# A change to a kernel

A Trainium2 kernel in raw Bass. Each change is traced through the code before it is run; then its result is given, and at the end why.

## The inputs

From the reference program:

~~~python
kernel_name = 'mk_recurrent_d2_jaxref_r8_b9d7a4'
~~~

The reference program's inputs, by name, type and shape:

~~~text
L0_attn_x: float32 [2, 1024, 256]
L0_attn_Wq: float32 [2048, 256]
L0_attn_Wk: float32 [512, 256]
L0_attn_Wv: float32 [512, 256]
L0_attn_Wo: float32 [256, 2048]
L0_ffn_gate_weight: float32 [8, 256]
L0_ffn_gate_up_weights: float32 [8, 352, 256]
L0_ffn_down_weights: float32 [8, 256, 176]
L0_ffn_shared_gate_up: float32 [704, 256]
L0_ffn_shared_down: float32 [256, 352]
L1_attn_W_in: float32 [8224, 256]
L1_attn_W_out: float32 [256, 2048]
L1_attn_gamma: float32 [2048]
L1_attn_beta: float32 [2048]
L1_attn_D: float32 [32, 64]
L1_ffn_wq_gate: int32 [704, 256]
L1_ffn_s_gate: float32 [704]
L1_ffn_wq_up: int32 [704, 256]
L1_ffn_s_up: float32 [704]
L1_ffn_wq_down: int32 [256, 704]
L1_ffn_s_down: float32 [256]
~~~

## The kernel

This version passes the check below. Parts that the changes do not touch are left out, as marked.

~~~python
from contextlib import ExitStack
import numpy as np
import concourse.bass as bass
from concourse import mybir
P = 128
F32 = mybir.dt.float32
F32R = mybir.dt.float32r
I32 = mybir.dt.int32
ALU = mybir.AluOpType
ACT = mybir.ActivationFunctionType
AX = mybir.AxisListType
B = 2
T = 1024
DM = 256
KT = DM // P
NC = T // P
HALF = 512
INNER = 2048
NT = INNER // P
KVH, REP = 4, 4
ROT = REP + 1
# ... lines 22 to 25 left out
NF0 = 14
# ... lines 27 to 30 left out
NF1 = 6
NF = NF0 + NF1
FW = KT * 2 * P + DM
HP = 16
XZBC = 4 * P
YSLOTS = 3
# ... lines 37 to 39 left out
SH = 32
LN_EPS = 1e-5
# ... lines 42 to 50 stand in the diff
def split_ssm(b, h):
    return b * (PARTS * KVH + HP) + PARTS * KVH + h
def expert_rows(tile):
    f, rows = tile * P, []
    while f < tile * P + P:
        end = min((f // FE + 1) * FE, tile * P + P)
        rows.append((f // FE, f - tile * P, end - tile * P))
# ... lines 58 to 63 stand in the diff
    def done(self, n):
        return n + 1 + self.credit
    def free(self, n, depth):
        return n + 1 + self.credit - depth
def build(nc, a):
    with ExitStack() as ctx:
        events = {}
        def event(name, owner, credit=16):
            e = Event(ctx.enter_context(nc.semaphore(name)), credit)
            events.setdefault(owner, []).append(e)
            return e
        def sem(name):
            return ctx.enter_context(nc.semaphore(name))
        def fixed(name, shape, dt=F32):
            return ctx.enter_context(nc.sbuf_tensor(name, shape, dt))
        x_res = fixed("x_res", [P, NC, DM])
        gate = fixed("gate", [P, NC, DM])
        xnT = [fixed(f"xnT_{s}", [P, KT, T], F32R) for s in ("hi", "lo")]
        ident4 = fixed("ident4", [P, HALF])
        causal = fixed("causal", [P, P])
        earlier = fixed("earlier", [P, NE * NE])
        w_out = fixed("w_out", [P, NT, DM])
        w_raw = fixed("w_raw", [P, KT * QKV])
        s_dn = fixed("s_dn", [P, DM])
        s_gu = fixed("s_gu", [P, NF1, 2])
# ... lines 89 to 94 stand in the diff
        ln_sd = fixed("ln_sd", [P, NC, 1])
        ln_rs = fixed("ln_rs", [P, NC, 1])
        eps = fixed("eps", [P, 1])
# ... lines 98 to 109 left out
            def shared(name, shape, dt=F32):
                return made.enter_context(nc.sbuf_tensor(name, shape, dt))
            return made, shared
        done, shared = group()
        fw_raw = shared("fw_raw", [P, 2, FW])
        done.close()
        done, shared = group()
# ... lines 117 to 121 left out
        done, shared = group()
# ... lines 123 to 125 left out
        done, shared = group()
        yt = shared("yt", [P, HP, T])
        done.close()
        done, shared = group()
# ... lines 130 to 146 left out
        done, shared = group()
# ... lines 148 to 161 left out
        done, shared = group()
# ... lines 163 to 181 left out
        done, shared = group()
        dec_e = shared("dec_e", [SH, T])
        dec_t = shared("dec_t", [SH, T])
        dec_s = shared("dec_s", [SH, T])
        dec_p = shared("dec_p", [SH, T])
        dec_w = shared("dec_w", [SH, T])
# ... lines 188 to 198 stand in the diff
        shared("below", [P, (max(att_early_end, ssm_early_end, out0_end) - nc.sbuf_base) // 4])
        fw = [[shared(f"fw_{s}0", [P, FW], F32R) for s in ("hi", "lo")], fw1]
        done.close()
        done, shared = group()
# ... lines 203 to 207 left out
        ps = ctx.enter_context(nc.psum_tensor("ps", [P, 8, 512], F32))
# ... lines 209 to 214 left out
        w_out_in = sem("w_out_in")
# ... lines 216 to 222 left out
        own_dve, own_act, a_clear = sem("own_dve"), sem("own_act"), sem("att_state_clear")
        rin_step, in_step, s_prep = sem("den_step"), sem("inner_ln_step"), sem("dec_prefix_step")
# ... lines 225 to 229 left out
        ln_hi, ln_lo = event("ln_hi", "act"), event("ln_lo", "dve")
# ... lines 231 to 235 left out
        f_gu, f_silu, f_comb = event("f_gu", "pe"), event("f_silu", "act"), event("f_comb", "pool")
        f_hid, f_hi, f_lo = event("f_hid", "dve"), event("f_hi", "act"), event("f_lo", "dve")
        f_dn, f_sum = event("f_dn", "pe"), event("f_sum", "dve")
# ... lines 239 to 243 left out
        a_nd, a_out = event("a_nd", "pe"), event("a_out", "act")
        s_loga, s_dec = event("s_loga", "pe"), event("s_dec", "act")
# ... lines 246 to 249 left out
        s_pz, s_z = event("s_pz", "pe"), event("s_z", "act")
        s_sc, s_mt, s_up, s_st = event("s_sc", "pe"), event("s_mt", "dve"), event("s_up", "pe"), event("s_st", "dve")
# ... lines 252 to 258 stand in the diff
        p_shift, p_base, p_gate = event("p_shift", "act"), event("p_base", "pool"), event("p_gate", "act")
        p_sg, p_res = event("p_sg", "dve"), event("p_res", "dve")
# ... lines 261 to 265 left out
        def end_phase(eng, b, phase):
            eng.drain().then_inc(phase_end, 1)
            eng.wait_ge(phase_end, 4 * (b * PHASES + phase + 1))
        block = ctx.enter_context(nc.Block())
        @block.sync
        def _(sp):
# ... lines 272 to 287 left out
            for b in range(0, B):
# ... lines 289 to 315 left out
                sp.dma_start(dec_dram[1], dec_p[:]).then_inc(dec_out, 16)
                sp.wait_ge(suffix_step, SUFFIX * (b + 1))
                sp.dma_start(dec_dram[2], dec_w[:]).then_inc(dec_out, 16)
                sp.wait_ge(dec_out, 48 * (b + 1))
                for h in range(HP):
                    n = b * HP + h
# ... lines 322 to 328 stand in the diff
                        toks = slice(hf * HALF, (hf + 1) * HALF)
                        sp.wait_ge(s_scan.sem, s_scan.done(2 * u - 1))
                        sp.dma_start(dec[:], dec_dram[0, 2 * h:2 * h + 2, toks].partition_broadcast(P)).then_inc(dec_in, 16)
                        sp.wait_ge(s_bw.sem, s_bw.done(u - 1))
# ... lines 333 to 346 left out
        def _(pool):
# ... lines 348 to 351 left out
            for b in range(0, B):
                def weights_lo(k, part):
                    n = b * NF + k
                    cols, hi, lo = ((slice(0, KT * 2 * P), f_wgh, f_wgl), (slice(KT * 2 * P, FW), f_wdh, f_wdl))[part]
# ... lines 356 to 382 left out
                def att_rotate(n, hf, r):
                    step, k = (2 * n + hf) * ROT + r, (hf * ROT + r) % 2
# ... lines 385 to 401 left out
                att_rotate(b * KVH, 1, 0)
# ... lines 403 to 410 stand in the diff
                    pool.wait_ge(f_hid.sem, f_hid.done(2 * (b * NF + NF0)))
                    nc.gpsimd.memset(w[:, :, P - 1:P], 1.0)
                    nc.gpsimd.tensor_copy(w[:, :, 0:P - 1], dec_t[:].rearrange("p (c t) -> p c t", t=P)[:, :, 1:P]).then_inc(suffix_step, 1)
                    for k in range(SUFFIX - 1):
                        reach = 1 << k
                        pool.wait_ge(f_hid.sem, f_hid.done(2 * (b * NF + NF0) + 1 + k))
# ... lines 417 to 443 left out
                for c in range(NC):
                    n = b * NC + c
                    pool.wait_ge(p_shift.sem, p_shift.done(n))
                    nc.gpsimd.tensor_tensor(shift[:, c % 2, :], shift[:, c % 2, :], affine[:, 1, :], ALU.add).then_inc(p_base.sem, 1)
                    pool.wait_ge(p_base.sem, p_base.done(3 * n))
# ... lines 449 to 455 stand in the diff
            def three_passes(out, left, right):
                steps = [(k, l, r) for k in range(KT) for l, r in SPLITS]
# ... lines 458 to 476 stand in the diff
                                      lambda r, kk: xnT[r][:, kk, hf * HALF:(hf + 1) * HALF])
# ... lines 478 to 484 stand in the diff
                pe.wait_ge(f_hi.sem, f_hi.done(u))
                pe.wait_ge(f_lo.sem, f_lo.done(u))
                for j in range(4):
                    c = 4 * hf + j
                    for x, (l, r) in enumerate(SPLITS):
                        mm = nc.tensor.matmul(ps[:, 4 + c // 2, (c % 2) * DM:(c % 2 + 1) * DM], hidT[l][0:rows, hf, j * P:(j + 1) * P],
                                              fw[k % 2][r][0:rows, KT * 2 * P:FW], start=(first and x == 0 and c % 2 == 0),
# ... lines 492 to 520 stand in the diff
                    pe.wait_ge(affine_sum, 2 * NT)
                    pe.wait_ge(s_mt.sem, s_mt.done(2 * last + 1))
# ... lines 523 to 525 left out
                pe.wait_ge(s_btok.sem, s_btok.done(last))
# ... lines 527 to 553 left out
                            mm.then_inc(p_stat.sem, 1)
# ... lines 555 to 561 stand in the diff
                                      lambda r, k: xnT[r][:, k, hf * HALF:(hf + 1) * HALF])
# ... lines 563 to 680 left out
                att_head(KVH - 1, True)
# ... lines 682 to 700 stand in the diff
                def project(bank, part, u):
                    hf, w = u % 2, u // 2 % 2
                    return three_passes(ps[:, bank, :], lambda l, k: w_in[w][l][:, k, part * P:(part + 1) * P],
                                        lambda r, k: xnT[r][:, k, hf * HALF:(hf + 1) * HALF])
                def turn(bank, src):
                    for j in range(4):
                        mm = nc.tensor.transpose(ps[:, bank, j * P:(j + 1) * P], src[:, j * P:(j + 1) * P], ident4[:, 0:P])
                    return mm
# ... lines 709 to 759 left out
                def unit_from_states(u):
                    pe.wait_ge(s_cp.sem, s_cp.done(u))
                    for j in range(4):
# ... lines 763 to 766 left out
                        mm = nc.tensor.matmul(ps[:, 6, j * P:(j + 1) * P], ssm_state[:, c - 1, :], cTp[:, j * P:(j + 1) * P], start=False, stop=True,
                                              skip_group_check=True)
# ... lines 769 to 797 left out
                unit_updates(u)
# ... lines 799 to 805 stand in the diff
            def split_hi(hi, raw):
                nc.scalar.activation(hi, raw, ACT.Copy).then_inc(w_hi.sem, 1)
# ... lines 808 to 869 stand in the diff
                        act.wait_ge(s_pz.sem, s_pz.done(2 * HP * (b + 1) - 1))
                    nc.scalar.activation(wo[0][:, t, :], w_out[:, t, :], ACT.Copy).then_inc(p_wh.sem, 1)
                def y_hi(hf, t):
                    n = (2 * b + hf) * NT + t
                    act.wait_ge(p_mm.sem, p_mm.done(n - YSLOTS))
                    act.wait_ge(s_out.sem, s_out.done(2 * (b * HP + t) + hf))
                    nc.scalar.activation(ys[0][:, n % YSLOTS, :], yt[:, t, hf * HALF:(hf + 1) * HALF], ACT.Copy,
                                         scale=gamma_beta[:, t, 0:1]).then_inc(p_yh.sem, 1)
# ... lines 878 to 889 left out
                last = 2 * HP * (b + 1) - 1
# ... lines 891 to 914 left out
            nc.scalar.activation(w_dec[0][:].rearrange("p k c -> p (k c)"), gate[:, 1, :], ACT.Copy).then_inc(init_step, 1)
            for b in range(0, B):
# ... lines 917 to 923 stand in the diff
                end_phase(act, b, 0)
                act.wait_ge(rt_mm.sem, rt_mm.done(b))
                nc.scalar.activation(rt_T[:].rearrange("p (h t) -> p h t", h=2), ps[0:NE, 2:4, :], ACT.Copy).then_inc(rt_copy.sem, 1)
                silu(b, 0, 0)
                act.wait_ge(rt_dve.sem, rt_dve.done(b * 9 + 2))
                nc.scalar.activation(rt_l[:], rt_l[:], ACT.Exp).then_inc(rt_exp.sem, 1)
# ... lines 930 to 955 left out
                def rope_act(n, hf, r):
                    step, k = (2 * n + hf) * ROT + r, (hf * ROT + r) % 2
# ... lines 958 to 1021 left out
                    att_head(i, False)
# ... lines 1023 to 1033 stand in the diff
                    split_hi(w_in[w][0][:], w_raw[:, 0:KT * XZBC].rearrange("p (k c) -> p k c", k=KT))
# ... lines 1035 to 1047 stand in the diff
                    act.wait_ge(s_px.sem, s_px.done(u))
                    act.wait_ge(s_yg.sem, s_yg.done(u - 2))
                    nc.scalar.activation(xT[:, u % 2, :], ps[:, 2, :], ACT.Copy).then_inc(s_x.sem, 1)
# ... lines 1051 to 1102 left out
                btok_copy(u0)
# ... lines 1104 to 1110 stand in the diff
            def chunk(t, c):
                return t[:, bass.ds(c, 1), :].rearrange("p a d -> p (a d)")
            def ln_stats(n, c, slot, before):
                dve.wait_ge(ln_var.sem, ln_var.done(before))
                nc.vector.bn_stats(ln_st[:, slot, :], chunk(x_res, c)).then_inc(ln_stat.sem, 1)
            def ln_variance(n, slot, before):
                dve.wait_ge(ln_stat.sem, ln_stat.done(n))
                dve.wait_ge(ln_xn.sem, ln_xn.done(before))
                nc.vector.bn_aggr(ln_mv[:, slot, :], ln_st[:, slot, :]).then_inc(ln_var.sem, 1)
            def ln_root(n, slot):
                dve.wait_ge(ln_std.sem, ln_std.done(n))
                nc.vector.reciprocal(ln_rs[:, slot, :], ln_sd[:, slot, :]).then_inc(ln_rstd.sem, 1)
            def ln_norm(n, c, slot, s):
                dve.wait_ge(ln_rstd.sem, ln_rstd.done(n))
# ... lines 1125 to 1146 stand in the diff
                    ins = nc.vector.scalar_tensor_tensor(hidT[1][0:rows, hf, :], hid[0:rows, hf, :], scale, hidT[0][0:rows, hf, :],
                                                         ALU.mult, ALU.subtract)
                ins.then_inc(f_lo.sem, 1)
            def weights_lo1(b, k, part):
                n = b * NF + NF0 + k
                cols, hi, lo = ((slice(0, KT * 2 * P), f_wgh, f_wgl), (slice(KT * 2 * P, FW), f_wdh, f_wdl))[part]
                dve.wait_ge(hi.sem, hi.done(n))
                nc.vector.scalar_tensor_tensor(fw[k % 2][1][:, cols], fw_raw[:, k % 2, cols].bitcast(I32), ZERO_POINT, fw[k % 2][0][:, cols],
                                               ALU.subtract, ALU.subtract).then_inc(lo.sem, 1)
            def ffn0_unit(b, u):
                k, hf = u // 2, u % 2
                n = 2 * (b * NF + k) + hf
                if k < SHARED_TILES:
                    hidden(b, k, hf, f_silu, n)
# ... lines 1161 to 1194 stand in the diff
                        dve.wait_ge(s_sc.sem, s_sc.done(2 * HP * (b + 1) - 1))
                    dve.wait_ge(p_wh.sem, p_wh.done(b * NT + t))
                    nc.vector.tensor_tensor(wo[1][:, t, :], w_out[:, t, :], wo[0][:, t, :], ALU.subtract).then_inc(p_wl.sem, 1)
                def y_low(hf, t):
                    n = (2 * b + hf) * NT + t
                    dve.wait_ge(p_yh.sem, p_yh.done(n))
                    dve.wait_ge(p_mm.sem, p_mm.done(n - YSLOTS))
                    nc.vector.scalar_tensor_tensor(ys[1][:, n % YSLOTS, :], yt[:, t, hf * HALF:(hf + 1) * HALF], gamma_beta[:, t, 0:1],
                                                   ys[0][:, n % YSLOTS, :], ALU.mult, ALU.subtract).then_inc(p_yl.sem, 1)
                def step(k, ins):
                    ins.then_inc(in_step, 1)
                    dve.wait_ge(in_step, 6 * b + k)
# ... lines 1207 to 1218 left out
                def add_gated(c):
                    n = b * NC + c
                    dve.wait_ge(p_mm.sem, p_mm.done((2 * b + c // 4) * NT + NT - 1))
                    dve.wait_ge(p_gate.sem, p_gate.done(n))
                    dve.wait_ge(p_res.sem, p_res.done(n - 2))
                    nc.vector.tensor_tensor(sg1[:, c % 2], ps[:, c, 0:DM], chunk(gate, c), ALU.mult).then_inc(p_sg.sem, 1)
                    dve.wait_ge(p_sg.sem, p_sg.done(n))
                    dve.wait_ge(p_base.sem, p_base.done(3 * n + 2))
                    nc.vector.tensor_tensor(chunk(x_res, c), sg1[:, c % 2], chunk(x_res, c), ALU.add).then_inc(p_res.sem, 1)
# ... lines 1228 to 1248 left out
            for b in range(0, B):
                n0 = b * 2 * NC
# ... lines 1251 to 1256 left out
                ln_variance(n0 + NC - 1, NC - 1, n0 - 1)
                for c in range(NC):
# ... lines 1259 to 1267 stand in the diff
                def routed(k, ins):
# ... lines 1269 to 1322 left out
                def att_next_state(n, c):
# ... lines 1324 to 1331 left out
                    nc.vector.tensor_tensor(nxt, ps[:, 6, 0:P + 1], att_state[:, c % 2, :], ALU.add).then_inc(a_st.sem, 1)
                def att_head(i, last):
                    n = b * KVH + i
                    for hf in range(2):
# ... lines 1336 to 1341 stand in the diff
                        att_next_state(n, c)
# ... lines 1343 to 1360 left out
                        if q_ahead:
# ... lines 1362 to 1367 stand in the diff
                    feature(b * KVH, 0, r - 1)
                feature(b * KVH, 0, REP)
# ... lines 1370 to 1372 left out
                for i in range(0, KVH - 1):
# ... lines 1374 to 1398 stand in the diff
                    dve.wait_ge(s_dec.sem, s_dec.done(b))
# ... lines 1400 to 1432 left out
                def unit_states(u):
                    dve.wait_ge(s_up.sem, s_up.done(u))
                    dve.wait_ge(s_y.sem, s_y.done(u - 2))
                    for j in range(4 - u % 2):
# ... lines 1437 to 1439 left out
                        for h in range(2):
# ... lines 1441 to 1444 left out
                            else:
                                ins = nc.vector.scalar_tensor_tensor(ssm_state[q, c, q], ssm_state[q, c - 1, q], pdec[q, (c + 1) * P - 1:(c + 1) * P],
# ... lines 1447 to 1467 left out
                def affine_sums(t):
                    if t == 0:
                        dve.wait_ge(w_out_in, 16 * 2)
                    for x in range(2):
                        if t == 0:
                            ins = nc.vector.tensor_scalar(affine[:, x, :], w_out[:, t, :], gamma_beta[:, t, x:x + 1], None, ALU.mult)
                        else:
                            dve.wait_ge(affine_sum, 2 * t - 1 + x)
                            ins = nc.vector.scalar_tensor_tensor(affine[:, x, :], w_out[:, t, :], gamma_beta[:, t, x:x + 1], affine[:, x, :],
                                                                 ALU.mult, ALU.add)
                        ins.then_inc(affine_sum, 1)
# ... lines 1479 to 1485 stand in the diff
                    if u in (4, 5):
# ... lines 1487 to 1489 left out
                for hf in range(2):
                    dve.wait_ge(f_dn.sem, f_dn.done(2 * (b * NF + NF - 1) + hf))
                    for x in range(2 * hf, 2 * hf + 2):
                        ins = nc.vector.tensor_tensor(gate[:, 2 * x:2 * x + 2, :], ps[:, 4 + x, :].rearrange("p (c d) -> p c d", c=2),
# ... lines 1494 to 1498 left out
                decayed_scores(u0, 1)
# ... lines 1500 to 1506 stand in the diff
        return np.ascontiguousarray(w.T).reshape(-1, P, w.shape[0]).transpose(1, 0, 2)
# ... lines 1508 to 1541 left out
    g["ident4"] = np.tile(eye, (1, HALF // P))
# ... lines 1543 to 1560 left out
~~~

## The check

Each version is built for the chip and then run in the instruction-level simulator with its race detector on. The run must end, and the outputs must be finite and agree with the reference within bounds. A version can fail by a data race, a semaphore race, a deadlock, NaN or inf, wrong values, a read of memory that it has not written, or a refusal by the build. The simulator fills memory that was never written with NaN and refuses most reads of bytes that still belong to an earlier tile.

## Change 1, to the kernel above

~~~diff
--- before.py
+++ after.py
@@ -42,9 +42,10 @@
 DEN_EPS = 1e-6
 ZERO_POINT = 128.0
 SPLITS = ((0, 0), (0, 1), (1, 0))
-PHASES = 5
+PHASES = 4
 CONSTS = 9
 RAWS = KVH + HP
+EARLY_NORM = 6
 PARTS = 3
 def split_qkv(b, i, part):
     return b * (PARTS * KVH + HP) + PARTS * i + part
@@ -58,6 +59,14 @@
         f = end
     return rows
 COMB_LOADS = [sum(len(expert_rows(t)) for t in range(k, EXPERT_TILES, 2)) for k in range(2)]
+def unit(b, k, hf):
+    u = 2 * (b * NF + k) + hf
+    return u + {(NF0, 1): 1, (NF0 + 1, 0): -1}.get((k, hf), 0)
+def before(b, k, hf):
+    return unit(b, k - 1, hf) if k > 0 else unit(b, k, hf) - 2
+def ffn1(x):
+    return NF0 + FFN1_ORDER[x][0], FFN1_ORDER[x][1]
+FFN1_ORDER = [(0, 0), (1, 0), (0, 1), (1, 1)] + [(k, hf) for k in range(2, NF1) for hf in range(2)]
 class Event:
     def __init__(self, sem, credit):
         self.sem, self.credit = sem, credit
@@ -89,6 +98,7 @@
         router = [fixed(f"router_{s}", [P, KT, NE], F32R) for s in ("hi", "lo")]
         w_dec = [fixed(f"w_dec_{s}", [P, KT, P], F32R) for s in ("hi", "lo")]
         den = fixed("den", [P, NC, KVH * REP])
+        rin = fixed("rin", [P, NC, KVH * REP])
         ssm_state = fixed("ssm_state", [P, STATES, P])
         ln_st = fixed("ln_st", [P, NC, 6])
         ln_mv = fixed("ln_mv", [P, NC, 2])
@@ -188,11 +198,9 @@
         done.close()
         done, shared = group()
         xn = shared("xn", [P, 2, DM])
-        yn = shared("yn", [P, 2, INNER])
-        yT = shared("yT", [P, 2, NT, P])
         sg = shared("sg", [P, 2, DM])
-        rin = shared("rin", [P, 2, NT])
-        rin2 = shared("rin2", [P, 2, NT])
+        wa = [shared(f"wa_{s}", [P, NT, DM], F32R) for s in ("hi", "lo")]
+        yTs = [shared(f"yTs_{s}", [P, YSLOTS, HALF], F32R) for s in ("hi", "lo")]
         out0_end = nc.sbuf_base
         done.close()
         done, shared = group()
@@ -252,7 +260,8 @@
         s_i = event("s_i", "pe")
         s_y, s_yg, s_out = event("s_y", "pe"), event("s_yg", "dve"), event("s_out", "pool")
         s_sq, s_acc = event("s_sq", "act"), event("s_acc", "pool")
-        o_yn, o_tr, o_yT = event("o_yn", "dve"), event("o_tr", "pe"), event("o_yT", "act")
+        o_yn, o_tr = event("o_yn", "pool"), event("o_tr", "pe")
+        o_wh, o_wl, o_yh, o_yl = event("o_wh", "act"), event("o_wl", "dve"), event("o_yh", "act"), event("o_yl", "dve")
         o_mm, o_sg, o_res = event("o_mm", "pe"), event("o_sg", "dve"), event("o_res", "dve")
         p_wh, p_wl, p_yh, p_yl = event("p_wh", "act"), event("p_wl", "dve"), event("p_yh", "act"), event("p_yl", "dve")
         p_mm, p_stat, p_var, p_std, p_nm = event("p_mm", "pe"), event("p_stat", "pe"), event("p_var", "dve"), event("p_std", "act"), event("p_nm", "dve")
@@ -322,7 +331,7 @@
                     if h > 0:
                         weights(split_ssm(b, h), a["w_in"][h], KT * XZBC)
                     if h == 2:
-                        sp.wait_ge(o_mm.sem, o_mm.done(b * NC + NC - 1))
+                        sp.wait_ge(o_wl.sem, o_wl.done(b * NT + NT - 1))
                         sp.dma_start(w_out[:], a["w_out"]).then_inc(w_out_in, 16)
                     for hf in range(2):
                         u = 2 * n + hf
@@ -403,8 +412,16 @@
                 for i in range(0, KVH - 1):
                     att_head(i, False)
                 att_head(KVH - 1, True)
+                def normalised(n):
+                    hf, t = n // NT - 2 * b, n % NT
+                    pool.wait_ge(rin_step, 4 * b + (2 if t < (KVH - 1) * REP else 4))
+                    part = y[:, 4 * hf:4 * hf + 4, t * P:(t + 1) * P]
+                    nc.gpsimd.tensor_tensor(part, part, rin[:, 4 * hf:4 * hf + 4, t:t + 1].broadcast_to([P, 4, P]), ALU.mult).then_inc(o_yn.sem, 1)
+                for n in range(2 * b * NT, 2 * b * NT + EARLY_NORM):
+                    normalised(n)
                 end_phase(pool, b, 2)
-                end_phase(pool, b, 3)
+                for n in range(2 * b * NT + EARLY_NORM, 2 * (b + 1) * NT):
+                    normalised(n)
                 def decay_suffix():
                     w = dec_w[:].rearrange("p (c t) -> p c t", t=P)
                     pool.wait_ge(s_dec.sem, s_dec.done(b))
@@ -449,7 +466,7 @@
                     nc.gpsimd.tensor_tensor(shift[:, c % 2, :], shift[:, c % 2, :], gate[:, c, :], ALU.mult).then_inc(p_base.sem, 1)
                     pool.wait_ge(p_base.sem, p_base.done(3 * n + 1))
                     nc.gpsimd.tensor_tensor(x_res[:, c, :], shift[:, c % 2, :], x_res[:, c, :], ALU.add).then_inc(p_base.sem, 1)
-                end_phase(pool, b, 4)
+                end_phase(pool, b, 3)
         @block.tensor
         def _(pe):
             start(pe, "pe")
@@ -458,19 +475,18 @@
                 for j, (k, l, r) in enumerate(steps):
                     mm = nc.tensor.matmul(out, left(l, k), right(r, k), start=(j == 0), stop=(j == len(steps) - 1))
                 return mm
-            def ln_transposes(n, s):
+            def ln_transposes(n, s, bank):
                 pe.wait_ge(ln_xn.sem, ln_xn.done(n))
                 pe.wait_ge(ln_lo.sem, ln_lo.free(n, 2))
                 for k in range(KT):
-                    mm = nc.tensor.transpose(ps[:, 6 + s, k * P:(k + 1) * P], xn[:, s, k * P:(k + 1) * P], ident4[:, 0:P])
+                    mm = nc.tensor.transpose(ps[:, bank + s, k * P:(k + 1) * P], xn[:, s, k * P:(k + 1) * P], ident4[:, 0:P])
                 mm.then_inc(ln_tr.sem, 1)
             def gate_up(b, k, hf, together=False):
                 n = b * NF + k
-                u = 2 * n + hf
                 if hf == 0:
                     pe.wait_ge(f_wgh.sem, f_wgh.done(n))
                     pe.wait_ge(f_wgl.sem, f_wgl.done(n))
-                pe.wait_ge(f_hid.sem, f_hid.done(u - 2))
+                pe.wait_ge(f_hid.sem, f_hid.done(before(b, k, hf)))
                 for j in range(1 if together else 2):
                     mm = three_passes(ps[:, 2 * hf + j, :],
                                       lambda l, kk: fw[k % 2][l][:, (2 * kk + j) * P:(2 * kk + j + 1) * P],
@@ -478,7 +494,7 @@
                 mm.then_inc(f_gu.sem, 1)
             def down(b, k, hf, first, last, rows=P):
                 n = b * NF + k
-                u = 2 * n + hf
+                u = unit(b, k, hf)
                 if hf == 0:
                     pe.wait_ge(f_wdh.sem, f_wdh.done(n))
                     pe.wait_ge(f_wdl.sem, f_wdl.done(n))
@@ -492,29 +508,35 @@
                                               stop=(last and x == 2), skip_group_check=True)
                 mm.then_inc(f_dn.sem, 1)
             def out_proj0(b):
-                def turn(c, s):
-                    n = b * NC + c
-                    for q in range(4):
-                        pe.wait_ge(o_yn.sem, o_yn.done(4 * n + q))
-                        pe.wait_ge(o_yT.sem, o_yT.done(4 * n + q - 4))
-                        for t in range(4):
-                            mm = nc.tensor.transpose(ps[:, q, t * P:(t + 1) * P], yn[:, s, (4 * q + t) * P:(4 * q + t + 1) * P], ident4[:, 0:P])
-                        mm.then_inc(o_tr.sem, 1)
-                def project(c, s):
-                    n = b * NC + c
-                    pe.wait_ge(o_yT.sem, o_yT.done(4 * n + 3))
-                    pe.wait_ge(o_sg.sem, o_sg.done(n - 2))
-                    for t in range(NT):
-                        mm = nc.tensor.matmul(ps[:, 4 + s, 0:DM], yT[:, s, t, :], w_out[:, t, :], start=(t == 0), stop=(t == NT - 1))
+                def turn(n):
+                    hf, t = n // NT - 2 * b, n % NT
+                    pe.wait_ge(o_yn.sem, o_yn.done(n))
+                    pe.wait_ge(o_yl.sem, o_yl.done(n - 2))
+                    for j in range(4):
+                        mm = nc.tensor.transpose(ps[:, n % 2, j * P:(j + 1) * P], y[:, 4 * hf + j, t * P:(t + 1) * P], ident4[:, 0:P])
+                    mm.then_inc(o_tr.sem, 1)
+                def project(n):
+                    hf, t = n // NT - 2 * b, n % NT
+                    if hf == 0:
+                        pe.wait_ge(o_wh.sem, o_wh.done(b * NT + t))
+                        pe.wait_ge(o_wl.sem, o_wl.done(b * NT + t))
+                    pe.wait_ge(o_yh.sem, o_yh.done(n))
+                    pe.wait_ge(o_yl.sem, o_yl.done(n))
+                    for j in range(4):
+                        for x, (l, r) in enumerate(SPLITS):
+                            mm = nc.tensor.matmul(ps[:, 4 + 2 * hf + j // 2, (j % 2) * DM:(j % 2 + 1) * DM], yTs[l][:, n % YSLOTS, j * P:(j + 1) * P],
+                                                  wa[r][:, t, :], start=(t == 0 and x == 0 and j % 2 == 0), stop=(t == NT - 1 and x == 2),
+                                                  skip_group_check=True)
                     mm.then_inc(o_mm.sem, 1)
-                turn(0, 0)
-                for c in range(NC):
-                    if c + 1 < NC:
-                        turn(c + 1, (c + 1) % 2)
-                    project(c, c % 2)
-                    if c > 0:
-                        ln_transposes((b * 2 + 1) * NC + c - 1, (c - 1) % 2)
-                ln_transposes((b * 2 + 1) * NC + NC - 1, 1)
+                n0 = 2 * b * NT
+                turn(n0)
+                for n in range(n0, n0 + 2 * NT):
+                    if n + 1 < n0 + 2 * NT:
+                        turn(n + 1)
+                    project(n)
+                    t = n - n0 - NT
+                    if t >= 0 and t % 3 == 2 and t // 3 < 4:
+                        ln_transposes((b * 2 + 1) * NC + t // 3, t // 3 % 2, 2)
             def out_proj1(b):
                 last = 2 * HP * (b + 1) - 1
                 if b == 0:
@@ -555,7 +577,7 @@
             pe.wait_ge(consts_in, 16 * CONSTS)
             for b in range(0, B):
                 for c in range(NC):
-                    ln_transposes(b * 2 * NC + c, c % 2)
+                    ln_transposes(b * 2 * NC + c, c % 2, 6)
                 end_phase(pe, b, 0)
                 for hf in range(2):
                     mm = three_passes(ps[0:NE, 2 + hf, :], lambda l, k: router[l][:, k, :],
@@ -682,19 +704,37 @@
                 end_phase(pe, b, 2)
                 pe.wait_ge(w_out_in, 16 * (2 * b + 1))
                 out_proj0(b)
-                end_phase(pe, b, 3)
-                for hf in range(2):
-                    mm = three_passes(ps[:, 2 + hf, :], lambda l, k: w_dec[l][:, k, :],
-                                      lambda r, k: xnT[r][:, k, hf * HALF:(hf + 1) * HALF])
-                mm.then_inc(s_loga.sem, 1)
+                def decay(hf):
+                    for c in range(2 * (1 - hf), 4):
+                        pe.wait_ge(o_sg.sem, o_sg.done(b * NC + 4 + c))
+                    pe.wait_ge(ln_hi.sem, ln_hi.done((b * 2 + 1) * NC + 4 * hf + 3))
+                    pe.wait_ge(ln_lo.sem, ln_lo.done((b * 2 + 1) * NC + 4 * hf + 3))
+                    return three_passes(ps[:, 6 + hf, :], lambda l, k: w_dec[l][:, k, :],
+                                        lambda r, k: xnT[r][:, k, hf * HALF:(hf + 1) * HALF])
+                def ln_turned(c):
+                    ln_transposes((b * 2 + 1) * NC + c, c % 2, 2)
+                pe.wait_ge(o_yl.sem, o_yl.done(2 * (b + 1) * NT - 1))
+                pe.wait_ge(ln_hi.sem, ln_hi.done((b * 2 + 1) * NC + 3))
+                pe.wait_ge(ln_lo.sem, ln_lo.done((b * 2 + 1) * NC + 3))
                 gate_up(b, NF0, 0)
-                pe.wait_ge(s_dec.sem, s_dec.done(b))
-                gate_up(b, NF0, 1)
-                for u in range(2 * NF1):
-                    k = (u + 2) // 2
-                    if u + 2 < 2 * NF1:
-                        gate_up(b, NF0 + k, u % 2, together=(k == NF1 - 1))
-                    down(b, NF0 + u // 2, u % 2, u < 2, u >= 2 * NF1 - 2, rows=(64 if u >= 2 * NF1 - 2 else P))
+                ln_turned(4)
+                decay(0)
+                ln_turned(5)
+                gate_up(b, NF0 + 1, 0)
+                ln_turned(6)
+                ln_turned(7)
+                decay(1).then_inc(s_loga.sem, 1)
+                gate_up(b, *ffn1(2))
+                for x in range(2 * NF1):
+                    if 0 < x < 2 * NF1 - 2:
+                        gate_up(b, *ffn1(x + 2), together=(FFN1_ORDER[x + 2][0] == NF1 - 1))
+                    k, hf = FFN1_ORDER[x]
+                    if x == 2:
+                        pe.wait_ge(s_dec.sem, s_dec.done(b))
+                    if x == 0:
+                        for c in range(4):
+                            pe.wait_ge(o_sg.sem, o_sg.done(b * NC + c))
+                    down(b, NF0 + k, hf, k == 0, k == NF1 - 1, rows=(64 if k == NF1 - 1 else P))
                 def ssm_weights(h):
                     pe.wait_ge(w_hi.sem, w_hi.done(split_ssm(b, h)))
                     pe.wait_ge(w_split.sem, w_split.done(split_ssm(b, h)))
@@ -799,7 +839,7 @@
                 for u in range(2 * b * HP, 2 * (b + 1) * HP):
                     ssm_unit(u)
                 out_proj1(b)
-                end_phase(pe, b, 4)
+                end_phase(pe, b, 3)
         @block.scalar
         def _(act):
             start(act, "act")
@@ -808,62 +848,60 @@
             def ln_std_of(n, slot):
                 act.wait_ge(ln_var.sem, ln_var.done(n))
                 nc.scalar.activation(ln_sd[:, slot, :], ln_mv[:, slot, 1:2], ACT.Sqrt, bias=eps[:, 0:1]).then_inc(ln_std.sem, 1)
-            def ln_hi_of(n, c, s):
+            def ln_hi_of(n, c, s, bank):
                 act.wait_ge(ln_tr.sem, ln_tr.done(n))
-                nc.scalar.activation(xnT[0][:, :, bass.ds(c * P, P)], ps[:, 6 + s, 0:DM].rearrange("p (k c) -> p k c", k=KT),
+                nc.scalar.activation(xnT[0][:, :, bass.ds(c * P, P)], ps[:, bank + s, 0:DM].rearrange("p (k c) -> p k c", k=KT),
                                      ACT.Copy).then_inc(ln_hi.sem, 1)
             def silu(b, k, hf, scale=1.0, rows=P):
-                u = 2 * (b * NF + k) + hf
-                act.wait_ge(f_gu.sem, f_gu.done(u))
-                act.wait_ge(f_hid.sem, f_hid.done(u - 2))
+                act.wait_ge(f_gu.sem, f_gu.done(unit(b, k, hf)))
+                act.wait_ge(f_hid.sem, f_hid.done(before(b, k, hf)))
                 nc.scalar.activation(silu_g[0:rows, hf, :], ps[0:rows, 2 * hf, :], ACT.Silu, scale=scale).then_inc(f_silu.sem, 1)
             def hidden_hi(b, k, hf, scale=1.0, rows=P):
-                u = 2 * (b * NF + k) + hf
-                act.wait_ge(f_hid.sem, f_hid.done(u))
-                act.wait_ge(f_dn.sem, f_dn.done(u - 2))
+                act.wait_ge(f_hid.sem, f_hid.done(unit(b, k, hf)))
+                act.wait_ge(f_dn.sem, f_dn.done(before(b, k, hf)))
                 nc.scalar.activation(hidT[0][0:rows, hf, :], hid[0:rows, hf, :], ACT.Copy, scale=scale).then_inc(f_hi.sem, 1)
             def weights_hi(b, k, part, raw, bias=0.0):
                 n = b * NF + k
+                used = unit(b, k - 2, 1) if k > 1 else 2 * (n - 2) + 1
                 act.wait_ge(fw_in[k % 2], 16 * (n // 2 + 1))
                 if part == 0:
-                    act.wait_ge(f_gu.sem, f_gu.done(2 * (n - 2) + 1))
+                    act.wait_ge(f_gu.sem, f_gu.done(used))
                     nc.scalar.activation(fw[k % 2][0][:, 0:KT * 2 * P], raw[:, 0:KT * 2 * P], ACT.Copy, bias=bias).then_inc(f_wgh.sem, 1)
                 else:
-                    act.wait_ge(f_dn.sem, f_dn.done(2 * (n - 2) + 1))
+                    act.wait_ge(f_dn.sem, f_dn.done(used))
                     nc.scalar.activation(fw[k % 2][0][:, KT * 2 * P:FW], raw[:, KT * 2 * P:FW], ACT.Copy, bias=bias).then_inc(f_wdh.sem, 1)
             def weights_hi0(b, k, part):
                 weights_hi(b, k, part, fw_raw[:, k % 2, :])
             def weights_hi1(b, k, part):
                 weights_hi(b, NF0 + k, part, fw_raw[:, k % 2, :].bitcast(I32), -ZERO_POINT)
             def out_proj0(b):
-                def turned(c, s, between):
-                    n = b * NC + c
-                    act.wait_ge(o_mm.sem, o_mm.done(n - 2))
-                    for q in range(4):
-                        if q == 2:
-                            between()
-                        act.wait_ge(o_tr.sem, o_tr.done(4 * n + q))
-                        nc.scalar.activation(yT[:, s, 4 * q:4 * q + 4, :].rearrange("p t c -> p (t c)"), ps[:, q, :],
-                                             ACT.Copy).then_inc(o_yT.sem, 1)
-                def step(c, s, last=False):
-                    n1 = (b * 2 + 1) * NC + c - 1
-                    def root():
-                        if c > 0:
-                            ln_std_of(n1, 1 - s)
-                    if last:
-                        root()
-                    else:
-                        turned(c + 1, 1 - s, root)
-                    if c > 0:
-                        ln_hi_of(n1, c - 1, 1 - s)
-                turned(0, 0, lambda: None)
-                for c in range(NC - 1):
-                    step(c, c % 2)
-                weights_hi1(b, 0, 0)
-                weights_hi1(b, 0, 1)
-                step(NC - 1, 1, last=True)
-                ln_std_of((b * 2 + 1) * NC + NC - 1, 1)
-                ln_hi_of((b * 2 + 1) * NC + NC - 1, NC - 1, 1)
+                def w_hi_of(t):
+                    if t == 0:
+                        act.wait_ge(w_out_in, 16 * (2 * b + 1))
+                    nc.scalar.activation(wa[0][:, t, :], w_out[:, t, :], ACT.Copy).then_inc(o_wh.sem, 1)
+                def y_hi(n):
+                    act.wait_ge(o_tr.sem, o_tr.done(n))
+                    act.wait_ge(o_mm.sem, o_mm.done(n - YSLOTS))
+                    nc.scalar.activation(yTs[0][:, n % YSLOTS, :], ps[:, n % 2, :], ACT.Copy).then_inc(o_yh.sem, 1)
+                n0, n1 = 2 * b * NT, (b * 2 + 1) * NC
+                for n in range(n0, n0 + 2 * NT):
+                    t = n - n0 - NT
+                    if t < 0:
+                        w_hi_of(n - n0)
+                    y_hi(n)
+                    if 0 <= t < 12 and t % 3 == 0:
+                        ln_std_of(n1 + t // 3, t // 3 % 2)
+                    if 3 <= t < 15 and t % 3 == 0:
+                        ln_hi_of(n1 + t // 3 - 1, t // 3 - 1, (t // 3 - 1) % 2, 2)
+                    if t in (1, 2, 4, 5):
+                        weights_hi1(b, *{1: (0, 0), 2: (0, 1), 4: (1, 0), 5: (1, 1)}[t])
+                for c in range(4, NC + 2):
+                    if c == 7:
+                        silu(b, NF0, 0, s_gu[:, 0, 0:1])
+                    if c < NC:
+                        ln_std_of(n1 + c, c % 2)
+                    if c >= 6:
+                        ln_hi_of(n1 + c - 2, c - 2, c % 2, 2)
             def out_proj1(b, z_silu, y_square):
                 def w_hi_of(t):
                     if t == 0:
@@ -917,7 +955,7 @@
                 for c in range(NC):
                     ln_std_of(b * 2 * NC + c, c)
                 for c in range(NC):
-                    ln_hi_of(b * 2 * NC + c, c, c % 2)
+                    ln_hi_of(b * 2 * NC + c, c, c % 2, 6)
                     if c == 0:
                         weights_hi0(b, 0, 0)
                         weights_hi0(b, 0, 1)
@@ -1023,11 +1061,11 @@
                 att_head(KVH - 1, True)
                 end_phase(act, b, 2)
                 out_proj0(b)
-                end_phase(act, b, 3)
-                act.wait_ge(s_loga.sem, s_loga.done(b))
-                nc.scalar.activation(dec_e[:].rearrange("p (h c) -> p h c", h=2), ps[0:SH, 2:4, :], ACT.Exp).then_inc(own_act, 1)
-                act.wait_ge(own_act, b + 1)
-                nc.scalar.activation(dec_t[:], dec_e[:], ACT.Exp, scale=-1.0).then_inc(s_dec.sem, 1)
+                def decay():
+                    act.wait_ge(s_loga.sem, s_loga.done(b))
+                    nc.scalar.activation(dec_e[:].rearrange("p (h c) -> p h c", h=2), ps[0:SH, 6:8, :], ACT.Exp).then_inc(own_act, 1)
+                    act.wait_ge(own_act, b + 1)
+                    nc.scalar.activation(dec_t[:], dec_e[:], ACT.Exp, scale=-1.0).then_inc(s_dec.sem, 1)
                 def ssm_prep(h, w):
                     act.wait_ge(w_raw_in, 16 * (b * RAWS + KVH + h + 1))
                     act.wait_ge(s_pz.sem, s_pz.done(2 * (b * HP + h - 1) - 1))
@@ -1035,13 +1073,15 @@
                 def first_pair():
                     act.wait_ge(dec_out, 48 * (b + 1))
                     ssm_prep(0, 0)
-                for u in range(2 * NF1):
-                    k, hf = u // 2, u % 2
+                for x, (k, hf) in enumerate(FFN1_ORDER):
                     rows = 64 if k == NF1 - 1 else P
-                    silu(b, NF0 + k, hf, s_gu[0:rows, k, 0:1], rows)
+                    if x == 2:
+                        decay()
+                    if x > 0:
+                        silu(b, NF0 + k, hf, s_gu[0:rows, k, 0:1], rows)
                     hidden_hi(b, NF0 + k, hf, s_gu[0:rows, k, 1:2], rows)
-                    if k + 1 < NF1:
-                        weights_hi1(b, k + 1, hf)
+                    if x > 1 and x // 2 + 1 < NF1:
+                        weights_hi1(b, x // 2 + 1, x % 2)
                     if k == NF1 - 1 and hf == 0:
                         first_pair()
                 def x_copy(u):
@@ -1104,7 +1144,7 @@
                 for u in range(u0, u0 + 2 * HP):
                     ssm_unit(u)
                 out_proj1(b, z_silu, y_square)
-                end_phase(act, b, 4)
+                end_phase(act, b, 3)
         @block.vector
         def _(dve):
             start(dve, "dve")
@@ -1125,22 +1165,20 @@
                 dve.wait_ge(ln_tr.sem, ln_tr.done(n - 2))
                 nc.vector.tensor_scalar(xn[:, s, :], chunk(x_res, c), ln_mv[:, slot, 0:1], ln_rs[:, slot, :],
                                         ALU.subtract, ALU.mult).then_inc(ln_xn.sem, 1)
-            def ln_low(n, c, s):
+            def ln_low(n, c, s, bank):
                 dve.wait_ge(ln_hi.sem, ln_hi.done(n))
-                nc.vector.tensor_tensor(xnT[1][:, :, bass.ds(c * P, P)], ps[:, 6 + s, 0:DM].rearrange("p (k c) -> p k c", k=KT),
+                nc.vector.tensor_tensor(xnT[1][:, :, bass.ds(c * P, P)], ps[:, bank + s, 0:DM].rearrange("p (k c) -> p k c", k=KT),
                                         xnT[0][:, :, bass.ds(c * P, P)], ALU.subtract).then_inc(ln_lo.sem, 1)
             def hidden(b, k, hf, source, step, together=False):
-                u = 2 * (b * NF + k) + hf
                 rows = 64 if together else P
                 dve.wait_ge(source.sem, source.done(step))
-                dve.wait_ge(f_hi.sem, f_hi.done(u - 2))
-                dve.wait_ge(f_lo.sem, f_lo.done(u - 2))
+                dve.wait_ge(f_hi.sem, f_hi.done(before(b, k, hf)))
+                dve.wait_ge(f_lo.sem, f_lo.done(before(b, k, hf)))
                 up = ps[64:P, 2 * hf, :] if together else ps[:, 2 * hf + 1, :]
                 nc.vector.tensor_tensor(hid[0:rows, hf, :], up, silu_g[0:rows, hf, :], ALU.mult).then_inc(f_hid.sem, 1)
             def hidden_lo(b, k, hf, scale=None, rows=P):
-                u = 2 * (b * NF + k) + hf
-                dve.wait_ge(f_hi.sem, f_hi.done(u))
-                dve.wait_ge(f_dn.sem, f_dn.done(u - 2))
+                dve.wait_ge(f_hi.sem, f_hi.done(unit(b, k, hf)))
+                dve.wait_ge(f_dn.sem, f_dn.done(before(b, k, hf)))
                 if scale is None:
                     ins = nc.vector.tensor_tensor(hidT[1][0:rows, hf, :], hid[0:rows, hf, :], hidT[0][0:rows, hf, :], ALU.subtract)
                 else:
@@ -1161,34 +1199,54 @@
                 else:
                     hidden(b, k, hf, f_comb, 2 * (b * EXPERT_TILES + k - SHARED_TILES) + hf)
                 hidden_lo(b, k, hf)
-            def out_proj0(b, divided):
-                def add_gated(c, s):
+            def out_proj0(b):
+                def w_low(t):
+                    dve.wait_ge(o_wh.sem, o_wh.done(b * NT + t))
+                    nc.vector.tensor_tensor(wa[1][:, t, :], w_out[:, t, :], wa[0][:, t, :], ALU.subtract).then_inc(o_wl.sem, 1)
+                def y_low(n):
+                    dve.wait_ge(o_yh.sem, o_yh.done(n))
+                    dve.wait_ge(o_mm.sem, o_mm.done(n - YSLOTS))
+                    nc.vector.tensor_tensor(yTs[1][:, n % YSLOTS, :], ps[:, n % 2, :], yTs[0][:, n % YSLOTS, :], ALU.subtract).then_inc(o_yl.sem, 1)
+                def add_gated(c):
                     n = b * NC + c
-                    dve.wait_ge(o_mm.sem, o_mm.done(n))
+                    dve.wait_ge(o_mm.sem, o_mm.done((2 * b + c // 4) * NT + NT - 1))
                     dve.wait_ge(o_res.sem, o_res.done(n - 2))
-                    nc.vector.tensor_tensor(sg[:, s], ps[:, 4 + s, 0:DM], chunk(gate, c), ALU.mult).then_inc(o_sg.sem, 1)
+                    nc.vector.tensor_tensor(sg[:, c % 2], ps[:, 4 + c // 2, (c % 2) * DM:(c % 2 + 1) * DM], chunk(gate, c), ALU.mult).then_inc(o_sg.sem, 1)
                     dve.wait_ge(o_sg.sem, o_sg.done(n))
-                    nc.vector.tensor_tensor(chunk(x_res, c), sg[:, s], chunk(x_res, c), ALU.add).then_inc(o_res.sem, 1)
-                def step(c, s):
-                    n1 = (b * 2 + 1) * NC + c
-                    if c + 2 < NC:
-                        divided(c + 2, s)
-                    add_gated(c, s)
-                    dve.wait_ge(o_res.sem, o_res.done(b * NC + c))
-                    ln_stats(n1, c, s, n1 - 2)
-                    ln_variance(n1, s, n1 - 2)
-                    if c > 0:
-                        ln_low(n1 - 1, c - 1, 1 - s)
-                    ln_root(n1, s)
-                    ln_norm(n1, c, s, s)
-                for c in range(2):
-                    divided(c, c)
-                for c in range(NC - 1):
-                    step(c, c % 2)
-                weights_lo1(b, 0, 0)
-                weights_lo1(b, 0, 1)
-                step(NC - 1, 1)
-                ln_low((b * 2 + 1) * NC + NC - 1, NC - 1, 1)
+                    nc.vector.tensor_tensor(chunk(x_res, c), sg[:, c % 2], chunk(x_res, c), ALU.add).then_inc(o_res.sem, 1)
+                    dve.wait_ge(o_res.sem, o_res.done(n))
+                    ln_stats(n1 + c, c, c % 2, n1 + c - 2)
+                    ln_variance(n1 + c, c % 2, n1 + c - 2)
+                def normal(c):
+                    ln_root(n1 + c, c % 2)
+                    ln_norm(n1 + c, c, c % 2, c % 2)
+                n0, n1 = 2 * b * NT, (b * 2 + 1) * NC
+                for n in range(n0, n0 + 2 * NT):
+                    t = n - n0 - NT
+                    if t < 0:
+                        w_low(n - n0)
+                    y_low(n)
+                    if 0 <= t < 12 and t % 3 == 0:
+                        add_gated(t // 3)
+                    if 0 <= t < 12 and t % 3 == 1:
+                        normal(t // 3)
+                    if 3 <= t < 15 and t % 3 == 0:
+                        ln_low(n1 + t // 3 - 1, t // 3 - 1, (t // 3 - 1) % 2, 2)
+                    if t in (2, 5, 8, 11):
+                        weights_lo1(b, *{2: (0, 0), 5: (0, 1), 8: (1, 0), 11: (1, 1)}[t])
+                add_gated(4)
+                add_gated(5)
+                normal(4)
+                add_gated(6)
+                normal(5)
+                ln_low(n1 + 4, 4, 0, 2)
+                hidden(b, NF0, 0, f_silu, unit(b, NF0, 0))
+                add_gated(7)
+                normal(6)
+                ln_low(n1 + 5, 5, 1, 2)
+                normal(7)
+                ln_low(n1 + 6, 6, 0, 2)
+                ln_low(n1 + 7, 7, 1, 2)
             def out_proj1(b, add_skip):
                 def w_low(t):
                     if t == 0:
@@ -1259,9 +1317,9 @@
                     ln_root(n0 + c, c)
                     ln_norm(n0 + c, c, c, c % 2)
                     if c > 1:
-                        ln_low(n0 + c - 2, c - 2, c % 2)
+                        ln_low(n0 + c - 2, c - 2, c % 2, 6)
                 for c in (NC - 2, NC - 1):
-                    ln_low(n0 + c, c, c % 2)
+                    ln_low(n0 + c, c, c % 2, 6)
                 end_phase(dve, b, 0)
                 hidden(b, 0, 0, f_silu, 2 * b * NF)
                 r0 = b * 9
@@ -1336,6 +1394,8 @@
                         q_ahead, kv_ahead = not last or hf == 0, not last
                         nxt = (n + hf, 1 - hf)
                         c = 4 * hf
+                        if last and hf == 1:
+                            reciprocals(0, (KVH - 1) * REP, 0)
                         mask(n, c + 1)
                         if q_ahead:
                             rope_mul(*nxt, 1)
@@ -1362,6 +1422,11 @@
                             mask(n + hf, (c + 4) % NC)
                         if kv_ahead:
                             feature(n + 1, hf, 0)
+                def reciprocals(h0, h1, step):
+                    dve.wait_ge(a_out.sem, a_out.done((b * KVH + h1 // REP - 1) * NC + NC - 1))
+                    nc.vector.tensor_scalar(rin[:, :, h0:h1], den[:, :, h0:h1], DEN_EPS, None, ALU.add).then_inc(rin_step, 1)
+                    dve.wait_ge(rin_step, 4 * b + 2 * step + 1)
+                    nc.vector.reciprocal(rin[:, :, h0:h1], rin[:, :, h0:h1]).then_inc(rin_step, 1)
                 rope_mul(b * KVH, 0, 0)
                 for r in range(1, ROT):
                     rope_mul(b * KVH, 0, r)
@@ -1374,25 +1439,14 @@
                     att_head(i, False)
                 att_head(KVH - 1, True)
                 end_phase(dve, b, 2)
-                def divided(c, s):
-                    n = b * NC + c
-                    dve.wait_ge(o_yn.sem, o_yn.done(4 * n - 5))
-                    nc.vector.tensor_scalar(rin[:, s, :], chunk(den, c), DEN_EPS, None, ALU.add).then_inc(rin_step, 1)
-                    dve.wait_ge(rin_step, 2 * (b * NC + c) + 1)
-                    nc.vector.reciprocal(rin2[:, s, :], rin[:, s, :]).then_inc(rin_step, 1)
-                    dve.wait_ge(rin_step, 2 * (b * NC + c) + 2)
-                    dve.wait_ge(o_tr.sem, o_tr.done(4 * n - 5))
-                    for q in range(4):
-                        nc.vector.tensor_tensor(yn[:, s, q * HALF:(q + 1) * HALF].rearrange("p (h e) -> p h e", e=P),
-                                                chunk(y, c)[:, q * HALF:(q + 1) * HALF].rearrange("p (h e) -> p h e", e=P),
-                                                rin2[:, s, 4 * q:4 * q + 4].unsqueeze(2).broadcast_to([P, 4, P]), ALU.mult).then_inc(o_yn.sem, 1)
-                out_proj0(b, divided)
-                end_phase(dve, b, 3)
+                reciprocals((KVH - 1) * REP, KVH * REP, 1)
+                out_proj0(b)
                 def ffn1_unit(u):
-                    k, hf = u // 2, u % 2
+                    k, hf = FFN1_ORDER[u]
                     last = k == NF1 - 1
                     rows = 64 if last else P
-                    hidden(b, NF0 + k, hf, f_silu, 2 * (b * NF + NF0 + k) + hf, together=last)
+                    if u > 0:
+                        hidden(b, NF0 + k, hf, f_silu, unit(b, NF0 + k, hf), together=last)
                     hidden_lo(b, NF0 + k, hf, s_gu[0:rows, k, 1:2], rows)
                 def prefix_starts():
                     starts = dec_t[:].rearrange("p (c t) -> p c t", t=P)[:, :, 0:1]
@@ -1479,7 +1533,7 @@
                 u0 = 2 * b * HP
                 for u in range(2 * NF1):
                     ffn1_unit(u)
-                    if u // 2 + 1 < NF1:
+                    if u > 1 and u // 2 + 1 < NF1:
                         weights_lo1(b, u // 2 + 1, u % 2)
                     if u == 3:
                         prefix_starts()
@@ -1500,7 +1554,7 @@
                 for u in range(u0, u0 + 2 * HP):
                     ssm_unit(u)
                 out_proj1(b, add_skip)
-                end_phase(dve, b, 4)
+                end_phase(dve, b, 3)
 def launch_arrays(inputs):
     f = {k: np.asarray(v) for k, v in inputs.items()}
     def rows_to_k(w):
~~~

### Trace

1. Hunks in order.
- PHASES becomes 4. New helpers `unit`, `before`, `ffn1` and `FFN1_ORDER`.
- SBUF: fixed `rin` [P,8,16]; out-projection group loses `yn`, `yT`, `rin`, `rin2` and gains `wa` (32 KiB) and `yTs` (12 KiB).
- Events: `o_yn` moves to pool; `o_wh`, `o_wl`, `o_yh`, `o_yl` are new.
- SP: the second `w_out` load waits `o_wl`.
- Pool: `normalised` scales `y` in place, 6 of 32 units before the phase-2 end; the phase-3 barrier goes.
- PE: layer-norm transposes take a bank; `out_proj0` uses banks 0/1 for turns, 4 to 7 for sums, 2/3 for layer norm; decay goes to banks 6/7; FFN1 is reordered.
- ACT and DVE: matching splits, early silu and hidden of the first unit, `reciprocals`.

2. Unit numbering, relative to 2*(b*NF+NF0). `FFN1_ORDER` gives (0,0),(1,0),(0,1),(1,1),(2,0). `unit` gives (0,1): 1+1=2 and (1,0): 2-1=1, so 0,1,2,3,4 match issue order. `before` of (1,0) is 0, of (0,1) is 0, of (1,1) is 2, of (2,0) is 1. For k=0 in FFN0, u-2 is the previous batch's last tile, which is not remapped. Each gives the last user of the same `hf` buffer, or something later. PE issues gate_up 0,1,2 ahead, then x+2 for x=1..9: twelve in all.

3. Phase counting: phases 0,1,2,3 with `4 * (b * PHASES + phase + 1)` give 16 increments per batch, and all four engines end with 3. Any SP use of `phase_end` is not printed.

4. `rin`. Does Pool read before the write? The first call waits `a_out.done((b*KVH+2)*NC+7)`, raises 4b+1, waits it, and the reciprocal raises 4b+2. Pool waits 4b+2 for t<12 and 4b+4 otherwise; the second call uses 4b+3 and 4b+4. Columns 12 to 15 are written while Pool may read columns below 12: disjoint bytes. Shape [P,4,1] broadcasts to [P,4,P]; both operands are SBUF, which GpSimd requires. The early units are heads 0 to 5, covered by `a_out` of head 2, if that event covers `y` and `den`; its writer is left out. Batch 1's write to `rin` follows the phase ends that Pool joins.

5. Turning and splitting. `turn(n)` waits `o_yn.done(n)` and `o_yl.done(n-2)`; `y_low` waits `o_yh`, so both readers have left bank n%2 before PE rewrites it, and ACT and DVE do not read one bank together. The Trainium skill's PSUM page makes such pairs collide even when both read; the chain through `o_yh` avoids it. Slot n%3 waits `o_mm.done(n-3)`. First trip: turn(0), turn(1), project(0) waits `o_wh`, `o_wl`, `o_yh`, `o_yl` of 0. Middle, n=16: turn(17) waits `o_yl(15)`, and project(16) opens bank 6. Last: project(31), no turn.

6. Accumulation: `start` falls on t=0, x=0, even j. For bank 4, j=0 clears the bank and accumulates its three products; j=1 finds its columns clear and overwrites first. No second clear follows, so the shared-bank idiom of that PSUM page holds. `add_gated(c)` waits project 15 for c<4 and 31 otherwise, so DVE reads 4/5 while PE fills 6/7.

7. Layer norm in the loop. t=0: `add_gated(0)` and `ln_std_of(0)`; t=1: `normal(0)`; t=2: PE transposes into bank 2; t=3: `ln_hi_of(0)`, then `ln_low(0)` after `ln_hi`. Could this form a cycle? y_low(18) precedes project(18), which precedes the transpose; ACT's t=3 wait comes later. For c=3: add t=9, normal t=10, transpose t=11, hi and low t=12. Slot reuse is held by `ln_xn.done(n-2)`, `ln_tr.done(n-2)` and `ln_lo.free(n, 2)`.

8. The tail. PE: gate_up(0,0) into banks 0/1 after the last `o_yl` and after `ln_hi`, `ln_lo` of chunk 3; ln_turned(4); decay(0), which waits `o_sg` of chunks 6 and 7. Does DVE reach add_gated(7)? It does add 4, add 5, normal 4, add 6, normal 5, ln_low 4, hidden, add 7. The hidden needs ACT's silu, which stands after `ln_hi_of` 4, which needs ln_turned(4), already issued. So decay(0) is released. Then ln_turned(5), gate_up(1,0) after the first `f_hid`; normal(6) needs transpose 4; normal(7) needs transpose 5; ln_turned(7) needs ln_low(5). No cycle.

9. Odd range `range(2 * (1 - hf), 4)`: is bank 6 free for decay(0)? `o_sg` rises in chunk order, so chunk 7 implies 4 and 5. It overwaits but is safe. Decay(1) waits lower half 7 of both splits, so gate_up(0,1), issued after it, cannot hit banks 2/3 under `ln_hi` or `ln_low`.

10. FFN1 loop. x=0: down(0,0) into 4/5 after chunks 0 to 3. x=1: gate_up(1,1) waits f_hid 2, the hidden of (0,1) at DVE u=2. That needs ACT's decay and silu at x=2, which need down 0 for hidden_hi(1,0), but not down 1. x=2: gate_up(2,0) needs weights made at ACT and DVE x=2; `used` is unit(NF0,1)=2, already issued. Then `s_dec` guards down into banks 6/7 against ACT's exponent. weights_hi1(2,1) at x=3 waits f_dn 2, in x=2. Last: x=9 issues unit 11; x=10 and 11 only close.

11. Removed barrier. `dec_e` may lie over `xn`, `sg`, `wa` or `yTs`. ACT writes it after `s_loga`, raised by decay(1), which is behind every projection and transpose on PE and behind `ln_lo` of chunk 7. DVE waited `o_res` itself before those lows. `dec_t`, `dec_s`, `dec_p` and `dec_w` come after `s_dec`. `w_out` is reloaded only after the last `o_wl`, when both split readers are finished.

12. Early weights: tile 0 goes to `fw[0]`, placed above `out0_end`. Tile 1 goes to `fw1` during out_proj0; its address is left out, so overlap with `wa` cannot be judged. The group grows by about 12 KiB, but `below` takes a maximum with unseen ends, so no total can be formed.

13. Weighing: no printed line yields a cycle, a bank conflict or an unordered reuse. The riskiest new access is ACT's `dec_e` write without the phase barrier, closed by `decay(1).then_inc(s_loga.sem, 1)` behind its `ln_lo` wait. What remains is the hidden placement of `fw1` and the writer of `den`. The forecast is a pass.

Verdict before the run: it passes the check (chance of passing: 75 in 100).

### Result

The version passed the check. It also gave the right result on a Trainium2 chip.

## Why change 1 passed

A near version deadlocked:

~~~text
DeadlockException: Deadlock detected!
simulate(): machine quiescent with 33 timeline(s) still parked — deadlock:
  core 0 I-1198: parked on SemWait { wait: SyncWait { sync_type: semaphore, id: 181, ant_name: Some("s_dec"), wait_mode: sem_ge_imm, wait_value: Some(17), wait_reg: None }, receive_overhead_ns: 8 }
  core 0 I-14961: parked on SemWait { wait: SyncWait { sync_type: semaphore, id: 142, ant_name: Some("ln_tr"), wait_mode: sem_ge_imm, wait_value: Some(31), wait_reg: None }, receive_overhead_ns: 8 }
[cut]
~~~

From that version to this one:

~~~diff
--- before.py
+++ after.py
@@ -719,9 +719,9 @@
                 gate_up(b, NF0, 0)
                 ln_turned(4)
+                decay(0)
                 ln_turned(5)
                 gate_up(b, NF0 + 1, 0)
                 ln_turned(6)
                 ln_turned(7)
-                decay(0)
                 decay(1).then_inc(s_loga.sem, 1)
                 gate_up(b, *ffn1(2))
@@ -897,4 +897,6 @@
                         weights_hi1(b, *{1: (0, 0), 2: (0, 1), 4: (1, 0), 5: (1, 1)}[t])
                 for c in range(4, NC + 2):
+                    if c == 7:
+                        silu(b, NF0, 0, s_gu[:, 0, 0:1])
                     if c < NC:
                         ln_std_of(n1 + c, c % 2)
@@ -1076,5 +1078,6 @@
                     if x == 2:
                         decay()
-                    silu(b, NF0 + k, hf, s_gu[0:rows, k, 0:1], rows)
+                    if x > 0:
+                        silu(b, NF0 + k, hf, s_gu[0:rows, k, 0:1], rows)
                     hidden_hi(b, NF0 + k, hf, s_gu[0:rows, k, 1:2], rows)
                     if x > 1 and x // 2 + 1 < NF1:
@@ -1238,4 +1241,5 @@
                 normal(5)
                 ln_low(n1 + 4, 4, 0, 2)
+                hidden(b, NF0, 0, f_silu, unit(b, NF0, 0))
                 add_gated(7)
                 normal(6)
@@ -1442,5 +1446,6 @@
                     last = k == NF1 - 1
                     rows = 64 if last else P
-                    hidden(b, NF0 + k, hf, f_silu, unit(b, NF0 + k, hf), together=last)
+                    if u > 0:
+                        hidden(b, NF0 + k, hf, f_silu, unit(b, NF0 + k, hf), together=last)
                     hidden_lo(b, NF0 + k, hf, s_gu[0:rows, k, 1:2], rows)
                 def prefix_starts():
~~~

The code decides: each engine's queue is issued in order, so a wait must not need something queued behind it.

PE's tail runs `gate_up(b, NF0 + 1, 0)` before `ln_turned(6)`. That gate_up reuses banks 0 and 1 and waits `f_hid.done(before(b, k, hf))`, the hidden of unit 0. The hidden must therefore be issued before ACT or DVE needs transpose 6.

Here it is. ACT runs `silu(b, NF0, 0, s_gu[:, 0, 0:1])` at `c == 7`, before `ln_hi_of` of chunk 6. DVE runs `hidden(b, NF0, 0, f_silu, unit(b, NF0, 0))` right after `ln_low` of chunk 4. `if x > 0` and `if u > 0` drop the later copies.

In the near version both stood only in the FFN loops, behind `ln_hi_of` and `ln_low` of chunk 7. The message shows `ln_tr` awaited at 31 = 14 + 1 + 16; with b = 0, 14 = 8 + 6, so ACT was at chunk 6. PE was likely parked on `f_hid`, a line not among those shown. The `s_dec` wait for 17 = 0 + 1 + 16 follows from it: PE never reached decay(1).

Moving `decay(0)` does not cut that cycle; the move alone was not run. In its new place its waits for `o_sg` of chunks 6 and 7 are met, since unit 0's hidden needs only the earlier silu.

The trace in hindsight. Step 8 decided it: it walked ACT and DVE to the early silu and hidden, then released decay(0) and gate_up(1,0).

Step 2 is false in "of (0,1) is 0": `before(b, NF0, 1)` is `unit(b, NF0 - 1, 1)`, relative -1. Step 10 does not rest on it.

Step 11 is false in placing `dec_t` after `s_dec`: ACT's write of `dec_t` is the instruction that raises `s_dec`. That write comes after `dec_e` and so after `s_loga`, which orders it just as well.

Step 13 ranked the `dec_e` write as riskiest; the near run points to the order in step 8.

The pass settles, for the check, the space and `fw1` placement left open in step 12. Steps 3, 4 and 12 touched left-out lines: SP's use of `phase_end`, the writer of `y` and `den`, and the other groups' ends.

To carry over. When a phase barrier is removed and next-phase matmuls are interleaved with the old phase's transposes, check for each bank-reuse wait that the other engines queue its producer ahead of any wait on a transpose issued later.
